# A change to a kernel

A Trainium2 kernel in raw Bass. Each change is traced through the code before it is run; then its result is given, and at the end why.

## The inputs

From the reference program:

~~~python
kernel_name = 'mk_seq_preln_d2_jaxref_r8_545c63'
~~~

The reference program's inputs, by name, type and shape:

~~~text
L0_attn_h_t: float32 [2, 1024, 128]
L0_attn_W_DQ: float32 [128, 32]
L0_attn_b_DQ: float32 [32]
L0_attn_W_UQ: float32 [32, 1024]
L0_attn_b_UQ: float32 [1024]
L0_attn_W_DKV: float32 [128, 32]
L0_attn_b_DKV: float32 [32]
L0_attn_W_UK: float32 [32, 1024]
L0_attn_b_UK: float32 [1024]
L0_attn_W_UV: float32 [32, 1024]
L0_attn_b_UV: float32 [1024]
L0_attn_W_QR: float32 [32, 256]
L0_attn_b_QR: float32 [256]
L0_attn_W_KR: float32 [128, 32]
L0_attn_b_KR: float32 [32]
L0_attn_W_O: float32 [1024, 128]
L0_attn_b_O: float32 [128]
L0_ffn_gate_w: float32 [8, 128]
L0_ffn_expert_gate: float32 [8, 352, 128]
L0_ffn_expert_up: float32 [8, 352, 128]
L0_ffn_expert_down: float32 [8, 128, 352]
L0_ffn_shared_gate: float32 [352, 128]
L0_ffn_shared_up: float32 [352, 128]
L0_ffn_shared_down: float32 [128, 352]
L1_attn_w_qkv: float32 [128, 384]
L1_attn_w_out: float32 [128, 128]
L1_ffn_Wr: float32 [128, 8]
L1_ffn_br: float32 [8]
L1_ffn_W1: float32 [8, 128, 128]
L1_ffn_b1: float32 [8, 128]
L1_ffn_W2: float32 [8, 128, 128]
L1_ffn_b2: float32 [8, 128]
~~~

## The kernel

This version passes the check below. Parts that the changes do not touch are left out, as marked.

~~~python
from contextlib import ExitStack
import numpy as np
import concourse.bass as bass
from concourse import mybir
ALU = mybir.AluOpType
ACT = mybir.ActivationFunctionType
AX_X = mybir.AxisListType.X
F32 = mybir.dt.float32
F32R = mybir.dt.float32r
BF16 = mybir.dt.bfloat16
I32 = mybir.dt.int32
P = 128
D = 128
B, S = 2, 1024
T = B * S
NT = T // P
TS = S // P
CH = 512
NCH = T // CH
TC = CH // P
# ... lines 21 to 27 left out
QH = S // CH
# ... lines 29 to 35 left out
TOPK = 2
NB = TS * TOPK + E0 - 1
# ... lines 38 to 45 left out
HG = 4
# ... lines 47 to 71 left out
def max_slots(u):
# ... lines 73 to 82 left out
    return [[p if p and p[0] < U0 else None for p in row] + [None] * (5 - len(row)) for row in slots]
# ... lines 84 to 94 left out
            parts = [((i0, 0, P), (i0 + 2, P, 3 * P)), ((i0 + 1, 0, 2 * P),), ((i0 + 3, 0, CH),)]
        else:
            parts = [((i, 0, CH),) for i in range(i0, i0 + TC)]
        tiles += [(r, c, p) for r in range(HG) for p in parts]
    return tiles
MX1 = [maxima1(u) for u in range(U1)]
MX1_FROM = [{(i0, c): [m[1] == c and m[2][0][0] // TC * TC == i0 for m in MX1[u]].index(True)
             for i0, c in ((TC, 1), (TC, 0), (0, 0))} for u in range(U1)]
MX1_END = [[sum(len(m[2]) for m in MX1[u][:s + 1]) for s in range(len(MX1[u]))] for u in range(U1)]
N_MX1, NMX1 = len(MX1[0]), MX1_END[0][-1]
MX1_SPLIT = [MX1_FROM[u][(0, 0) if half_of(u, 1) == 0 else (TC, 1)] for u in range(U1)]
def first_bank(s):
    if s < MX1_SPLIT[0]:
        return (6, 4, 5)[s % 3]
    return (0, 1, 6)[s % 3] if s < 32 else s % 2
BANK_BEFORE = [max([n for n in range(s) if first_bank(n) == first_bank(s)], default=None) for s in range(N_MX1)]
LAST_IN_CTX_BANK = max(s for s in range(N_MX1) if first_bank(s) == 6)
FIRST_AHEAD, SECOND_AHEAD = 18, 2
SPLIT1_STEP = (MX1_SPLIT[1] + HG - 1) // HG
def first_slot(u, place):
    if u:
        return MX1_SPLIT[u] + place + 2 * HG
    steps, rest = K1_SPLIT[0] * HG, (K1 - K1_SPLIT[0]) * HG
    if place < steps:
        return FIRST_AHEAD + (N_MX1 - FIRST_AHEAD) * place // steps
    return N_MX1 + SECOND_AHEAD + -(-(place - steps) * (N_MX1 - HG - SECOND_AHEAD) // rest)
NSTACK1 = 2 * (HG + 1)
STACK1_KEYS = {0: (1, 1, 0), 1: (1, 1, 2), 4: (2, 0, 0), 5: (2, 0, 2)}
FRONT_MIX, FRONT_STATS, FRONT_RSTD, FRONT_XN = ((28, 29), (33, 34)), (30, 35), ((31, 32), (36, 37)), (33, 38)
FRONT_TURN, FRONT_QKV = (33, 39), (34, 40)
FIRST_KEYS, FIRST_QUERIES, FIRST_MAX = 41, 43, 44
FIRST_KEY_COPIES = {41: (0, 1), 42: (2, 3)}
SECOND_TURN = {(0, 6, 1): 2, (1, 6, 0): 3}
# ... lines 128 to 134 stand in the diff
W_EXP1 = 3 * D + 1
OUT_TURN, OUT_MM = {(2, 0): 0, (2, 1): 1}, {(3, 1): 0, (4, 0): 1}
LAST_TURN, ROUTE_AT, CHOOSE_AT = {(6, 1): 0, (8, 0): 1}, (7, 0), (8, 1)
OUT_ADD_AT, ROUTE_DVE_AT = {3: 0, 4: 1}, 7
N_NORM = 2 * TC + 5 + 3 * NEWTON
class Steps:
    def __init__(self, sem):
        self.sem, self.n = sem, 0
    def mark(self, ins):
        ins.then_inc(self.sem, 1)
        self.n += 1
        return self.n
def build(nc, d, out):
    with ExitStack() as ctx:
        def sb(name, shape, dt=F32):
            return ctx.enter_context(nc.sbuf_tensor(name, shape, dt))
        def sem(name):
            return ctx.enter_context(nc.semaphore(name))
        ps = ctx.enter_context(nc.psum_tensor("ps", [P, 8, CH], F32))
        ps_wide, ps_pair, ps_ctx, ps_misc = ps[:, 0:4, :], ps[:, 4:6, :], ps[:, 6, :], ps[:, 7, :]
        MAX0_BANKS, TURN0_BANK, DEN_BANK, ST0_BANKS, CTX_BANK = (0, 1, 7), 2, 3, (4, 5), 6
        MAX1_BANKS, ST1_BANKS, TURN1_BANK = (0, 1), (2, 3, 4, 5), 7
        MAX0_BANKS_FIRST = (4, 5, 7)
        PREP_BANKS, VO_BANK, VO_BIAS_BANK, CKV_BANK, Z0_BANKS_FIRST = (0, 1), 6, 3, 1, (2, 3)
        XNT_BANKS, CQ_BANKS, KV_BANKS, TURN0_BANKS_FIRST = (4, 5, 0, 0), (6, 0, 6, 6), (7, 1, 2, 3), (4, 5, 2, 3)
        x = sb("x", [P, NT, D])
        xn = sb("xn", [P, NT, D])
        xs, ys = ([nc.dram_tensor(f"{n}{b}", (NQ * QUAD * P, D), F32, kind="Internal").ap() for b in range(B)]
                  for n in ("to_experts", "of_experts"))
        xnT = sb("xnT", [P, T])
        stats = sb("stats", [P, NT, 6])
        mv = sb("mv", [P, NT, 2])
        lnv = sb("lnv", [P, 5, NT])
# ... lines 168 to 195 left out
        key_stack1 = [stacks[:, i * HG * S:(i + 1) * HG * S].rearrange("p (r n) -> p r n", r=HG) for i in range(2)]
# ... lines 197 to 203 left out
        first_rows, last_rows = (xnT[:, i * S:(i + 1) * S].rearrange("p (t k n) -> p t k n", t=TC, k=TOPK) for i in range(2))
        moved_rows = xn[:, TS:NT, :].rearrange("p (t k) n -> p t k n", k=TOPK)
        gathered = [first_rows, moved_rows, first_rows, last_rows]
# ... lines 207 to 215 left out
        share = sb("share", [P, NT, TOPK])
# ... lines 217 to 223 left out
        slot_f = sb("slot_f", [P, TOPK, TS])
        slot_i = sb("slot_i", [P, B, TOPK, TS], I32)
        slot_n = sb("slot_n", [P, 3, TOPK, TS], I32)
# ... lines 227 to 248 left out
                    vo[:].rearrange("p c g n -> p (c g n)")]
        wr = sb("wr", [P, E1])
        br = sb("br", [1, E1])
        rt = wm[0:1, 3, 4 * D:4 * D + 6 * B * E1].rearrange("p (a b e) -> p a b e", a=6, b=B)
        rt64 = wm[0:1, 3, 0:2 * B * E1 * E1].rearrange("p (a b e j) -> p a b e j", a=2, b=B, e=E1)
        ecount = sb("ecount", [1, E1])
        idx_f = sb("idx_f", [1, B, 2])
        idx_i = sb("idx_i", [1, B, 2], I32)
        experts1 = wm[:, 0:E1, WCOLS - W_EXP1:WCOLS]
        chosen = wm[:, 4:4 + B * TOPK, 0:W_EXP1].rearrange("p (b k) n -> p b k n", b=B)
        half_b2 = wm[:, E0, 0:B * D].rearrange("p (b n) -> p b n", b=B)
        x_in = [sem(f"x_in{i}") for i in range(NCH)]
        w0_in, wm_in, w1_in, exp1_in, out_done = map(sem, ("w0_in", "wm_in", "w1_in", "exp1_in", "out_done"))
        proj_in, zmap_in, vo_in = map(sem, ("proj_in", "zmap_in", "vo_in"))
        consts = sem("consts")
        identr_ok, ones_ok, fixed = sem("identr_ok"), sem("ones_ok"), sem("fixed")
        rows_fixed = sem("rows_fixed")
        ln_stats, ln_aggr, ln_var, ln_root, ln_step, half_step, ln_xn, ln_turn, ln_xT = map(
            sem, ("ln_stats", "ln_aggr", "ln_var", "ln_root", "ln_step", "half_step", "ln_xn", "ln_turn", "ln_xT"))
        prep_mm, prep_done = sem("prep_mm"), sem("prep_done")
        cq_mm, cq_hi, cq_lo, kv_mm, kv_done, ckv_mm, ckv_done = map(
            sem, ("cq_mm", "cq_hi", "cq_lo", "kv_mm", "kv_done", "ckv_mm", "ckv_done"))
        cq_copied, ctx_T, rden_ok, pair_add, den_mm, bias_add = map(sem, ("rden_ok", "cq_copied", "ctx_T", "pair_add", "den_mm", "bias_add"))
        v_copied, ctx1_T, ctx1_turn = map(sem, ("v_copied", "ctx1_T", "ctx1_turn"))
        v_ones = sem("v_ones")
        z_mm, z_hi, z_lo, mx_neg_ok, mx_ok, mx1_ok = map(sem, ("z_mm", "z_hi", "z_lo", "mx_neg_ok", "mx_ok", "mx1_ok"))
        s_mm, max_done, m_split, m_turn, m_rows = map(sem, ("s_mm", "max_done", "m_split", "m_turn", "m_rows"))
        st_mm, exp_done, pv_mm, ctx_out = map(sem, ("st_mm", "exp_done", "pv_mm", "ctx_out"))
        o_mm, o_add = map(sem, ("o_mm", "o_add"))
        gate_mm, gate_step, gate_exp, gate_sub = map(sem, ("gate_mm", "gate_step", "gate_exp", "gate_sub"))
        chosen_in, count_mm, slot_ok, block_ok = map(sem, ("chosen_in", "count_mm", "slot_ok", "block_ok"))
        xs_zero, scattered = sem("xs_zero"), [sem(f"scattered{b}") for b in range(B)]
        x_load, y_store = ([sem(f"{n}{i}") for i in range(2)] for n in ("x_load", "y_store"))
# ... lines 282 to 288 stand in the diff
        w_early_ok, w_hi_ok, w_lo_ok = map(sem, ("w_early_ok", "w_hi_ok", "w_lo_ok"))
        norm_step, norm_xn, norm_turn, norm_xT = map(sem, ("norm_step", "norm_xn", "norm_turn", "norm_xT"))
        qkv_mm, qk_out, v_out = map(sem, ("qkv_mm", "qk_out", "v_out"))
        pool_rope_mul, pool_rope = map(sem, ("pool_rope_mul", "pool_rope"))
        staged, stack_turn, stacked = map(sem, ("staged", "stack_turn", "stacked"))
        keys_zero = [sem(f"keys_zero{i}") for i in range(2)]
        stage_fixed = sem("stage_fixed")
        s1_mm, max1_done, m1_split, m1_turn, m1_rows = map(
            sem, ("s1_mm", "max1_done", "m1_split", "m1_turn", "m1_rows"))
        st1_mm, masked1, exp1_done, pv1_mm, ctx1_out = map(sem, ("st1_mm", "masked1", "exp1_done", "pv1_mm", "ctx1_out"))
        o1_turn, o1_T, o1_mm, o1_add = map(sem, ("o1_turn", "o1_T", "o1_mm", "o1_add"))
        last_step, last_xn, last_turn, last_xT = map(sem, ("last_step", "last_xn", "last_turn", "last_xT"))
        rt_mm, rt_step, idx_ok, chosen_ok, b2_step, b2_add = map(
            sem, ("rt_mm", "rt_step", "idx_ok", "chosen_ok", "b2_step", "b2_add"))
        f_mm, gelu_done, y_mm, y_add = map(sem, ("f_mm", "gelu_done", "y_mm", "y_add"))
        N_CONST = 3
        def z_bank(u, k):
            return Z0_BANKS_FIRST[k % 2] if u == 0 or (u == 1 and k < 2) else TURN0_BANK
        def max_bank(u, n):
            return MAX0_BANKS_FIRST[n % 3] if u == 0 else MAX0_BANKS[((u - 1) * NMX0 + n) % 3]
        def turn_bank(u, k):
            return TURN0_BANKS_FIRST[k] if u == 0 else TURN0_BANK
        def pt0(k, i):
            return pt[:, HQ * (k % 2) + i, :]
        def sums(u, j):
            return pair_sum[j % 2 + (2 if u >= SUMS_MOVE else 0)]
        def half_rows(u, c):
            r0 = HP * DC * ((c + u) % 2)
            return slice(r0, r0 + HP * DC)
        def ctx_rows(pp, i):
            h, c = i // QH, i % QH
            g = HP * ((c + pp) % 2) + h
            return slice(DC * g, DC * (g + 1))
# ... lines 322 to 328 left out
        def key_piece(u, r, c):
            return first_stack[:, r, :] if u == c == 0 else key_stack1[u % 2][:, r, c * CH:(c + 1) * CH]
# ... lines 331 to 350 left out
        def _(sp):
# ... lines 352 to 358 left out
            for c in range(2, NCH):
# ... lines 360 to 372 left out
            def load(q):
                b, g = q // NQ, q % NQ
                if g == 0:
                    sp.wait_ge(scattered[b], 16 * TOPK * TS)
# ... lines 377 to 397 left out
            sp.wait_ge(ed_mm, NCH)
# ... lines 399 to 401 left out
            for c in range(NCH):
                sp.wait_ge(y_add, c + 1)
                sp.dma_start(od[c], x[:, c * TC:(c + 1) * TC, :]).then_inc(out_done, 16)
            sp.wait_ge(out_done, 16 * NCH)
        @block.gpsimd
        def _(pool):
# ... lines 408 to 431 left out
            for c in range(2, NCH):
# ... lines 433 to 471 left out
            pool.wait_ge(ln_turn, NCH)
            for u in range(U0):
                for j in range(NPAIR if u + 1 < U0 else 2):
                    if u + 1 < U0:
                        pair_adds(u, j)
                    elif j == 0:
                        early_low_weights()
                    if u and j == 1:
                        contexts_out(u - 1)
                    if j == 1 and u + 1 < U0:
                        low_max(u + 1)
                    if u == 0:
                        xc = x[:, j * TC:(j + 1) * TC, :]
                        nc.gpsimd.tensor_tensor(xc, xc, vo_bias[:].unsqueeze(1).broadcast_to([P, TC, D]),
                                                ALU.add).then_inc(bias_add, 1)
                    if u in (UH - 1, UH) and j < QH:
                        if j == 0:
                            pool.wait_ge(st_mm, u * TS * HQ)
                        copy_cq((u + 1) % 2, 1, j)
            def scatter(b):
                pool.wait_ge(slot_ok, b + 1)
                for k in range(TOPK):
                    for i in range(TS):
                        nc.gpsimd.indirect_dma_start(
                            xs[b], bass.IndirectOffsetOnAxis(ap=slot_i[:, b, k, i:i + 1], axis=0),
                            xn[:, b * TS + i, :], None).then_inc(scattered[b], 16)
            def gather(c, ts=range(TC)):
                b = c // QH
                if c % QH == 0:
                    for i in range(2):
                        pool.wait_ge(y_store[i], 16 * (b + 1) * NQ // 2)
                if c == 1:
                    pool.wait_ge(scattered[1], 16 * TOPK * TS)
                if c == 2:
                    pool.wait_ge(mix_add, TC * TOPK)
                if c == 3:
                    pool.wait_ge(eu_mm, 3 * NCH)
                for t in ts:
                    for k in range(TOPK):
                        i = c % QH * TC + t
                        nc.gpsimd.indirect_dma_start(
                            gathered[c][:, t, k, :], None, ys[b],
                            bass.IndirectOffsetOnAxis(ap=slot_i[:, b, k, i:i + 1], axis=0),
                            ).then_inc(gathered_in[c], 16)
            pool.wait_ge(xs_zero, 16 * B * (-(-NQ * QUAD * D // (TS * P))))
            scatter(0)
            nc.gpsimd.memset(first_stack[:, 0:HG, :].bitcast(F32), 0.0).then_inc(first_zero, 1)
            scatter(1)
            pool.wait_ge(prep_mm, 4)
            pool.wait_ge(den_mm, U0 * NPAIR)
            nc.gpsimd.memset(v1[:, :, :, :, DH:DH + 1], 1.0).then_inc(v_ones, 1)
            gather(0)
            gather(1)
            none = zero[:].unsqueeze(2).unsqueeze(3).broadcast_to([P, TS, HG, DH])
            def stage_keys(u, pp):
                if u >= 2:
                    pool.wait_ge(stack_turn, u * 4 - 5)
                stage(u, 0, kstage[pp], big[:, 1], (0, 8, 16))
            def stage_queries(u, pp):
                if u >= 2:
                    pool.wait_ge(m1_turn, u * 2 - 2)
                stage(u, 1, qstage[pp], big[:, 0], (0, 16, 8))
            def stage(u, n, dst, src, cols, ts=slice(0, TS), done=None):
                done = (u + 1) * 8 + 4 * n if done is None else done
                val = src.rearrange("p t b n -> p t (b n)")[:, ts, u * HG * DH:(u + 1) * HG * DH]
                raw = rawqk[:, n, ts].rearrange("p t (h w) -> p t h w", w=DH)
                pool.wait_ge(staged, done)
                nc.gpsimd.tensor_copy(rawqk[:, n, ts], val).then_inc(staged, 1)
                hi_a, hi_b, lo = (dst[:, ts, :, c:c + DH] for c in cols)
                pool.wait_ge(staged, done + 1)
                zeros = none[:, ts]
                nc.gpsimd.tensor_tensor(hi_a, raw, zeros, ALU.add).then_inc(staged, 1)
                if n == 1:
                    nc.gpsimd.memset(dst[:, ts, :, 3 * DH:3 * DH + 2].bitcast(F32), 0.0)
                nc.gpsimd.tensor_tensor(hi_b, raw, zeros, ALU.add).then_inc(staged, 1)
                pool.wait_ge(staged, done + 2)
                nc.gpsimd.tensor_tensor(lo, raw, hi_a.bitcast(F32), ALU.subtract).then_inc(staged, 1)
            def first_stage(c, n):
                ts = slice(c * TC, (c + 1) * TC)
                if n == 0:
                    stage(0, 0, kstage[0], big[:, 1], (0, 8, 16), ts, 8 * c)
                else:
                    stage(0, 1, qstage[0], big[:, 0], (0, 16, 8), ts, 8 * c + 4)
            def stage_values(u, pp):
                if u >= 2:
                    pool.wait_ge(pv1_mm, u * K1 - K1)
                nc.gpsimd.tensor_copy(v_cur[pp].rearrange("p t h w -> p t (h w)"),
                                      v1.rearrange("p t b h w -> p t (b h w)")
                                      [:, :, u * HG * (DH + 1):(u + 1) * HG * (DH + 1)]).then_inc(v_copied, 1)
            def mask(u, k):
                if DIAG1[u][k]:
                    pool.wait_ge(exp1_done, u * (2 * K1) + (2 * k + 2))
                for o, w in DIAG1[u][k]:
# ... lines 565 to 570 stand in the diff
                for t in range(TC):
                    nc.gpsimd.tensor_scalar(xn[:, t, :], x[:, c * TC + t, :], mv[:, c % 2 * TC + t, 0:1],
                                            norm[:, c % 2, 3, t:t + 1], ALU.subtract, ALU.mult).then_inc(norm_xn, 1)
            def pool_ropes(c, n):
                a, done = 1 - n, 2 * c + n
                i0, b, h = c % 2 * TC, c // 2, DH // 2
                qk = big[:, a, i0:i0 + TC, b, :].rearrange("p t (h w) -> p t h w", w=DH)
                space = xnT[:, c % 2 * S:(c % 2 + 1) * S] if c >= QH else half[:, 2 * a * CH:2 * (a + 1) * CH]
                scratch = space.rearrange("p (k t h w) -> p k t h w", k=2, t=TC, w=DH)
                ta, tb = scratch[:, 0], scratch[:, 1]
                def over_heads(tab, lo, hi):
# ... lines 582 to 588 stand in the diff
                nc.gpsimd.tensor_tensor(tb[:, :, :, 0:h], qk[:, :, :, h:DH], over_heads(sin, 0, h), ALU.mult).then_inc(pool_rope_mul, 1)
                nc.gpsimd.tensor_tensor(tb[:, :, :, h:DH], qk[:, :, :, 0:h], over_heads(sin, h, DH), ALU.mult).then_inc(pool_rope_mul, 1)
                pool.wait_ge(pool_rope_mul, 3 * (done + 1))
                nc.gpsimd.tensor_tensor(qk, ta, tb, ALU.add).then_inc(pool_rope, 1)
                pool.wait_ge(pool_rope, done + 1)
            pool.wait_ge(consts, N_CONST)
            pool.wait_ge(xs_zero, 16 * B * (-(-NQ * QUAD * D // (TS * P))))
            nc.gpsimd.memset(kstage[0][:, :, :, 3 * DH:3 * DH + 2].bitcast(F32), 1.0).then_inc(stage_fixed, 1)
            pool.wait_ge(stage_fixed, 1)
            for n in range(2):
                pool_ropes(0, n)
                first_stage(0, n)
            pool.wait_ge(x_turn, Q_ALL)
            nc.gpsimd.memset(kstage[1][:].bitcast(F32), 0.0).then_inc(stage_fixed, 1)
            for n in range(2):
                pool_ropes(1, n)
                first_stage(1, n)
            pool.wait_ge(v_out, TS)
            pool.wait_ge(v_ones, 1)
            stage_values(0, 0)
            pool.wait_ge(bu_mm, N_ALL)
            nc.gpsimd.memset(qstage[1][:].bitcast(F32), 0.0).then_inc(stage_fixed, 1)
            pool.wait_ge(stage_fixed, 3)
            nc.gpsimd.memset(kstage[1][:, :, :, 3 * DH:3 * DH + 2].bitcast(F32), 1.0).then_inc(stage_fixed, 1)
            pool.wait_ge(stage_fixed, 4)
# ... lines 614 to 625 stand in the diff
                    gather(3, [k - 3])
# ... lines 627 to 632 stand in the diff
                if u + 2 < U1 and u != U1 // B - 2:
                    stage_keys(u + 2, u % 2)
                for k in range(K1_SPLIT[u]):
                    mask(u, k)
                    if u == U1 // B - 2 and k == 0:
                        pool_ropes(3, 0)
                if u == U1 // B - 2:
                    stage_keys(u + 2, u % 2)
                    pool_ropes(3, 1)
                if u + 2 < U1:
                    stage_queries(u + 2, u % 2)
                if u + 1 < U1:
                    stage_values(u + 1, 1 - u % 2)
                if u == 1:
                    second_xn(3)
                    for n in range(2):
                        pool_ropes(2, n)
                for k in range(K1_SPLIT[u], K1):
                    mask(u, k)
            for b in range(B):
                pool.wait_ge(chosen_ok, TOPK * (b + 1))
                b2 = [chosen[:, b, k, 2 * D + 1:W_EXP1] for k in range(TOPK)]
                nc.gpsimd.tensor_tensor(half_b2[:, b], b2[0], b2[1], ALU.add).then_inc(b2_step, 1)
                pool.wait_ge(b2_step, 2 * b + 1)
                nc.gpsimd.tensor_scalar(half_b2[:, b], half_b2[:, b], 0.5, None, ALU.mult).then_inc(b2_step, 1)
                pool.wait_ge(b2_step, 2 * b + 2)
                for c in range(b * QH, (b + 1) * QH):
                    pool.wait_ge(last_xn, (c + 1) * TC)
                    xc = x[:, c * TC:(c + 1) * TC, :]
                    nc.gpsimd.tensor_tensor(xc, xc, half_b2[:, b].unsqueeze(1).broadcast_to([P, TC, D]),
                                            ALU.add).then_inc(b2_add, 1)
        @block.scalar
        def _(act):
# ... lines 666 to 723 left out
            def second_xnT(c):
                act.wait_ge(ln_turn, NCH + c + 1)
# ... lines 726 to 849 left out
            for i in range(N_ALL):
# ... lines 851 to 868 left out
                for c in range(NCH // B):
# ... lines 870 to 897 left out
            def choose(b):
# ... lines 899 to 901 left out
                for k in range(TOPK):
                    e = act.value_load(idx_i[0:1, b, k:k + 1], min_val=0, max_val=E1 - 1)
                    copy(chosen[:, b, k, :], experts1[:, bass.ds(e, 1), :].rearrange("p o n -> p (o n)")).then_inc(chosen_ok, 1)
            def gelu(c, k):
                if k == 0:
                    act.wait_ge(chosen_ok, TOPK * (c // QH + 1))
                act.wait_ge(f_mm, 2 * c + k + 1)
                if c == NCH - 1 and k == 0:
# ... lines 910 to 912 left out
            def first_unit1():
                for k in range(K1):
                    for g in range(2):
                        exps1(0, k, g, True)
                        if k == g == 0:
                            act.wait_ge(keys_zero[1], 1)
# ... lines 919 to 941 left out
            def unit1(u, pp, s=True, t=True):
                for k in range(K1):
                    for g in range(2):
# ... lines 945 to 951 left out
                        elif k in STACK1_KEYS:
# ... lines 953 to 980 left out
            copy(key_stack1[0][:, :, CH:S], zero[:].unsqueeze(2).broadcast_to([P, HG, CH])).then_inc(half_zero, 1)
# ... lines 982 to 1009 left out
        def _(pe):
# ... lines 1011 to 1066 left out
            def turn_max(u, k):
# ... lines 1068 to 1073 left out
                elif u:
# ... lines 1075 to 1127 left out
            def gate_logits(b, c):
                pe.wait_ge(ln_xT, NCH + 2 * b + (2 if b else c + 1))
# ... lines 1130 to 1145 left out
            def unit0(u, pp):
# ... lines 1147 to 1153 left out
                for k in range(TS):
# ... lines 1155 to 1163 left out
                    elif u:
# ... lines 1165 to 1205 left out
            for n in range(NMX0):
# ... lines 1207 to 1230 left out
                if n == 20:
                    pe.wait_ge(kv_done, NCH)
# ... lines 1233 to 1240 left out
            pe.wait_ge(cq_lo, NCH)
# ... lines 1242 to 1261 left out
            def shared_up(c, fs=range(3)):
                for f in fs:
# ... lines 1264 to 1270 left out
                    for bank, w0, done in ((gate_bank(n), 0, eg_mm), (up_bank(n), F0, eu_mm)):
                        mm(ps[0:m, bank, :], wm[:, E0, w0 + f * P:w0 + f * P + m], xnT[:, c * CH:(c + 1) * CH],
                           start=True, stop=True).then_inc(done, 1)
            def shared_down(c, ts=range(TC)):
# ... lines 1275 to 1277 left out
                elif c == 2:
# ... lines 1279 to 1291 left out
            for c in range(2, NCH):
# ... lines 1293 to 1301 left out
            def front_turn(c):
                pe.wait_ge(norm_xn, c * TC + TC)
                if c == 0:
                    pe.wait_ge(moe_add, B + 1)
# ... lines 1306 to 1324 left out
            def turn_stack(u, pp, n, before):
# ... lines 1326 to 1328 left out
                elif n < 2:
# ... lines 1330 to 1336 left out
            def block_up(n):
# ... lines 1338 to 1343 left out
                for bank, w0, done in ((n % 2, 0, bg_mm), (2 + n % 2, F0, bu_mm)):
# ... lines 1345 to 1348 left out
                    mm(o, lo, whi, start=False, stop=True).then_inc(done, 1)
# ... lines 1350 to 1365 left out
            def scores_max1(u, pp, s):
# ... lines 1367 to 1369 left out
                if u == 0 and s == MX1_SPLIT[0]:
                    pe.wait_ge(stacked, NSTACK1)
                    pe.wait_ge(silu_done, 3 * NCH)
# ... lines 1373 to 1383 left out
                elif s >= 2:
                    pe.wait_ge(max1_done, u * NMX1 + MX1_END[u][s - 2])
                elif u:
# ... lines 1387 to 1397 left out
            for i in range(N_ALL):
# ... lines 1399 to 1403 left out
                if i == 0:
                    pe.wait_ge(moe_add, B)
# ... lines 1406 to 1422 left out
                for c in range(NCH // B):
# ... lines 1424 to 1437 left out
            def turn_max1(u, pp, n, before):
                pe.wait_ge(m1_split, u * 4 + (2 * n + 2))
# ... lines 1440 to 1494 left out
            def maxima_piece(u, pp, s, k, r):
                for n in range(first_slot(u, HG * k + r), first_slot(u, HG * k + r + 1)):
                    if n < N_MX1:
                        scores_max1(u, pp, n)
                    elif s:
# ... lines 1500 to 1526 left out
            def hidden(c, k):
                if k == 0:
                    pe.wait_ge(last_xT, c + 1 if c else QH)
                    pe.wait_ge(chosen_ok, TOPK * (c // QH + 1))
# ... lines 1531 to 1534 left out
            def expert_out(c, ts=range(TC)):
# ... lines 1536 to 1539 left out
                for t in ts:
                    for k in range(TOPK):
                        ins = mm(ps[:, Y_BANKS[c % 2], t * P:(t + 1) * P], gelu_pt(c, k)[:, t * P:(t + 1) * P],
                                 chosen[:, c // QH, k, D:2 * D], start=(k == 0), stop=(k == TOPK - 1))
# ... lines 1544 to 1581 left out
            def unit1(u, pp, s=True, t=True):
                for k in range(K1):
                    for r in range(HG):
# ... lines 1585 to 1590 left out
                        elif k == 0 and s:
# ... lines 1592 to 1660 left out
        def _(dve):
# ... lines 1662 to 1771 left out
            def add_output1(c):
                dve.wait_ge(o_mm, c + 1)
                if c == 0:
                    dve.wait_ge(bias_add, NCH)
                xc = x[:, c * TC:(c + 1) * TC, :].rearrange("p t n -> p (t n)")
                v.tensor_tensor(xc, ps[:, OUT_BANKS[c], :], xc, ALU.add).then_inc(o_add, 1)
# ... lines 1778 to 1921 left out
            def slots(b):
# ... lines 1923 to 1940 left out
                for k in range(TOPK):
# ... lines 1942 to 1946 left out
                row, block, quad = (slot_n[:, j] for j in range(3))
                n = gs.mark(v.tensor_copy(row, slot_f[:]))
                dve.wait_ge(gate_step, n)
                gs.mark(v.tensor_scalar(block, row, 7, None, ALU.logical_shift_right))
                n = gs.mark(v.tensor_scalar(quad, row, 9, None, ALU.logical_shift_right))
# ... lines 1952 to 1971 left out
            def shares(b):
                ts = slice(b * TS, (b + 1) * TS)
                for k in range(TOPK):
# ... lines 1975 to 1977 left out
                    n = gs.mark(v.tensor_reduce(share[:, ts, k], g8[:, 1, ts], AX_X, ALU.add))
                    dve.wait_ge(gate_step, n)
                n = gs.mark(v.tensor_reduce(g1[:, 1, ts], share[:, ts, :], AX_X, ALU.add))
# ... lines 1981 to 1985 left out
                gs.mark(v.tensor_tensor(share[:, ts, :], share[:, ts, :], over(g1[:, 3, ts], TOPK), ALU.mult))
# ... lines 1987 to 1991 left out
            def shared_add(c):
                dve.wait_ge(ed_mm, c + 1)
                xc = x[:, c * TC:(c + 1) * TC, :].rearrange("p t n -> p (t n)")
                v.tensor_tensor(xc, ps[:, DOWN_BANKS[c], :], xc, ALU.add).then_inc(moe_add, 1)
            dve.wait_ge(w0_in, 16 * W0_LOADS)
            probabilities(0)
            probabilities_normed(0)
            ranks(0, 0)
            last_sums(2)
            ranks(0, 1)
            slots(0)
            last_sums(3)
            block_experts(0)
            last_context(U0 - 1)
            shared_hidden(0, 0)
            shared_hidden(0, 1)
            for n, e in enumerate(LATE_EXPERTS):
                dve.wait_ge(w_hi_ok, n + 1)
                low_weights(e)
            for c in range(2, NCH):
                add_output1(c)
                second_stats(c * TC, (c + 1) * TC)
                shared_hidden(0 if c == 2 else 1, 2 if c == 2 else 0)
            half_var(1, 1)
            quick_estimate(1)
            shared_hidden(1, 1)
            quick_newton(1)
            shared_hidden(1, 2)
            quick_newton(1)
            quick_newton(1)
            dve.wait_ge(half_step, hs.n)
            norm_chunk(2)
            norm_chunk(3)
            shared_add(0)
            shared_add(1)
            probabilities(1)
# ... lines 2028 to 2034 stand in the diff
                    dve.wait_ge(mix_add, c * TC * TOPK + t + 1)
                xc = x[:, c * TC + t, :]
                v.scalar_tensor_tensor(out=xc, in0=gathered[c][:, t, k, :], scalar=share[:, c * TC + t, k:k + 1],
                                       in1=xc, op0=ALU.mult, op1=ALU.add).then_inc(mix_add, 1)
            def norm_op(c, n):
                i, n0, t0 = c % 2, c * N_NORM, c % 2 * TC
# ... lines 2041 to 2047 stand in the diff
                    v.bn_stats(stats[:, t0 + n, :], x[:, c * TC + n, :]).then_inc(norm_step, 1)
                elif n == TC:
                    v.tensor_copy(tmp, stats[:, t0:t0 + TC, 0]).then_inc(norm_step, 1)
                elif n < m:
                    t = t0 + n - TC - 1
                    v.bn_aggr(mv[:, t, :], stats[:, t, :]).then_inc(norm_step, 1)
                elif n == m:
                    v.tensor_scalar(var, mv[:, t0:t0 + TC, 1], EPS, None, ALU.add).then_inc(norm_step, 1)
                elif n == m + 1:
                    v.tensor_scalar(neg, var, -0.5, None, ALU.mult).then_inc(norm_step, 1)
                elif n == m + 2:
                    v.tensor_scalar(bits, var.bitcast(I32), 1, None, ALU.logical_shift_right).then_inc(norm_step, 1)
                elif n == m + 3:
                    v.tensor_scalar(r.bitcast(I32), bits, -1.0, float(0x5F3759DF), ALU.mult, ALU.add).then_inc(norm_step, 1)
                elif (n - m - 4) % 3 == 0:
                    v.tensor_tensor(tmp, r, r, ALU.mult).then_inc(norm_step, 1)
                elif (n - m - 4) % 3 == 1:
                    v.tensor_tensor(tmp, tmp, neg, ALU.mult).then_inc(norm_step, 1)
                else:
                    v.scalar_tensor_tensor(out=r, in0=tmp, scalar=1.5, in1=r, op0=ALU.add, op1=ALU.mult).then_inc(norm_step, 1)
            def front_mix(c, k):
                for t in range(TC):
                    mix(c, k, t)
            def front_stats(c):
                for n in range(2 * TC + 1):
                    norm_op(c, n)
            def front_rstd(c, part):
                middle = N_NORM - 2 * NEWTON
# ... lines 2076 to 2085 stand in the diff
                    dve.wait_ge(scattered[0], 16 * TOPK * TS)
                else:
                    dve.wait_ge(norm_turn, c)
                for t in range(TC):
                    v.tensor_scalar(xn[:, t, :], x[:, c * TC + t, :], mv[:, c * TC + t, 0:1], norm[:, c, 3, t:t + 1],
                                    ALU.subtract, ALU.mult).then_inc(norm_xn, 1)
            def front_qkv(t):
                bank = ps[:, FRONT_BANKS[1], :]
                dve.wait_ge(qkv_mm, TC + t + 1)
                v.tensor_copy(v1[:, TC + t, 0, :, 0:DH], bank[:, 2 * D:3 * D].rearrange("p (h w) -> p h w", w=DH)).then_inc(v_out, 1)
                v.tensor_copy(big[:, :, TC + t, 0, :], bank[:, 0:2 * D].rearrange("p (k n) -> p k n", k=2)).then_inc(qk_out, 1)
            def first_keys(r):
                dve.wait_ge(stack_turn, 1)
                rows = slice(RS * r, RS * (r + 1))
                v.tensor_copy(first_stack[rows, r, :], ps[rows, TURN1_BANK, :]).then_inc(stacked, 1)
            def first_queries():
                dve.wait_ge(stack_turn, 2)
                v.tensor_copy(first_stack[:, HG, :], ps[:, TURN1_BANK, :]).then_inc(stacked, 1)
            def block_x_lo(q):
                dve.wait_ge(xs_hi_ok, q + 1)
                w = QUADS[q % NQ] * P
                v.tensor_tensor(xs_lo[q % 2][:, 0:w], ps[:, XT_BANK, 0:w], xs_hi[q % 2][:, 0:w].bitcast(F32),
                                ALU.subtract).then_inc(xs_lo_ok, 1)
            def block_hidden(n):
                dve.wait_ge(bsilu, n + 1)
                dve.wait_ge(bu_mm, n + 1)
                v.tensor_tensor(pt[:, 2 + n % 2, 0:F0], ps[:, 2 + n % 2, 0:F0], pt[:, n % 2, 0:F0],
                                ALU.mult).then_inc(bh_done, 1)
            block_x_lo(0)
            probabilities_normed(1)
            block_hidden(0)
            for i in range(N_ALL):
                if i not in SHARED_AT:
# ... lines 2119 to 2140 left out
                for c in range(NCH // B):
# ... lines 2142 to 2165 left out
                    dst = (mx if i < TC else mx_part)[pp][:, n:n + 1]
                    tile = ps[:, max1_bank(u, s), o:o + w]
                    if c == i // TC:
                        v.tensor_tensor_reduce(tile, tile, later[:, CH - w:CH], 1.0, NEG, ALU.add, ALU.max,
                                               dst).then_inc(max1_done, 1)
                    else:
                        v.tensor_reduce(dst, tile, AX_X, ALU.max).then_inc(max1_done, 1)
            def split_max1(u, pp, n):
                dve.wait_ge(max1_done, u * NMX1 + (NMX1 if n else MX1_END[u][MX1_SPLIT[u] - 1]))
                t0 = half_of(u, n) * TC
                if t0:
                    part = mx_part[pp][:].rearrange("p (r t c) -> p r t c", r=HG, c=2)
                    v.tensor_tensor(mx[pp][:].rearrange("p (r t) -> p r t", r=HG)[:, :, TC:TS], part[:, :, :, 0],
                                    part[:, :, :, 1], ALU.max).then_inc(mx1_ok, 1)
                    dve.wait_ge(mx1_ok, u + 1)
                m = mx[pp][:].rearrange("p (r t) -> p t r", r=HG)[:, t0:t0 + TC, :]
                hi, lo = (qstage[pp][:, t0:t0 + TC, :, 3 * DH + i] for i in range(2))
                v.tensor_scalar(hi, m, -1.0, None, ALU.mult).then_inc(m1_split, 1)
                dve.wait_ge(m1_split, u * 4 + (2 * n + 1))
                v.scalar_tensor_tensor(out=lo, in0=m, scalar=-1.0, in1=hi.bitcast(F32), op0=ALU.mult,
                                       op1=ALU.subtract).then_inc(m1_split, 1)
            def contexts_out1(u, n):
                c = half_of(u, n)
                dve.wait_ge(ctx1_turn, u * 2 + (n + 1))
                a = ps[:, TURN1_BANK, :].rearrange("p (t r n) -> p t r n", t=TC, r=HG)
                r = rden[:].rearrange("p (t r) -> p t r", r=HG)
                v.reciprocal(r, a[:, :, :, DH]).then_inc(ctx1_out, 1)
                dve.wait_ge(ctx1_out, u * 4 + (2 * n + 1))
                dst = ao.rearrange("p t b n -> p t (b n)")[:, c * TC:(c + 1) * TC, bass.ds(u * (HG * DH), HG * DH)] \
                    .rearrange("p t (r w) -> p t r w", w=DH)
                v.tensor_tensor(dst, a[:, :, :, 0:DH], r.unsqueeze(3).broadcast_to([P, TC, HG, DH]),
                                ALU.mult).then_inc(ctx1_out, 1)
            def second_front_at(u, place):
# ... lines 2199 to 2205 stand in the diff
                    for r in range(HG):
                        for n in range(first_slot(u, HG * k + r), first_slot(u, HG * k + r + 1)):
                            if u == 0 and n == N_MX1:
                                split_max1(u, pp, 1)
                            if n < N_MX1:
                                maximum1(u, pp, n)
                            elif s:
                                maximum1(u + 1, 1 - pp, n - N_MX1)
                        second_front_at(u, HG * k + r)
                    if u and k == 0:
                        split_max1(u, pp, 1)
                    if k == (SPLIT1_STEP if u else K1 - 2) and s:
                        split_max1(u + 1, 1 - pp, 0)
                    if k == 2 and u:
                        contexts_out1(u - 1, 1)
                    if k == K1 - 2:
                        contexts_out1(u, 0)
                    if u == U1 - 1 and k in OUT_ADD_AT:
                        add_output2(OUT_ADD_AT[k])
                        last_norm(OUT_ADD_AT[k])
                    if u == U1 - 1 and k == ROUTE_DVE_AT:
                        route1(0)
            ls, rs = Steps(last_step), Steps(rt_step)
            def add_output2(c):
                dve.wait_ge(o1_mm, c + 1)
                xc = x[:, c * TC:(c + 1) * TC, :].rearrange("p t n -> p (t n)")
                v.tensor_tensor(xc, ps[:, OUT1_BANKS[c], :], xc, ALU.add).then_inc(o1_add, 1)
                dve.wait_ge(o1_add, c + 1)
                for t in range(c * TC, (c + 1) * TC):
                    n = ls.mark(v.bn_stats(stats[:, t, :], x[:, t, :]))
                dve.wait_ge(last_step, n)
                for t in range(c * TC, (c + 1) * TC):
                    ls.mark(v.bn_aggr(mv[:, t, :], stats[:, t, :]))
# ... lines 2239 to 2259 left out
            def route1(b):
                s_r, rank, pick = rt[:, 0, b, :], rt[:, 1, b, :], [rt[:, 2 + k, b, :] for k in range(TOPK)]
# ... lines 2262 to 2275 left out
                for k in range(TOPK):
# ... lines 2277 to 2279 left out
                for k in range(TOPK):
# ... lines 2281 to 2283 left out
            def add_expert(c):
                dve.wait_ge(b2_add, c + 1)
                dve.wait_ge(y_mm, c + 1)
                xc = x[:, c * TC:(c + 1) * TC, :].rearrange("p t n -> p (t n)")
                v.scalar_tensor_tensor(out=xc, in0=ps[:, Y_BANKS[c % 2], :], scalar=0.5, in1=xc,
# ... lines 2289 to 2369 left out
~~~

## The check

Each version is built for the chip and then run in the instruction-level simulator with its race detector on. The run must end, and the outputs must be finite and agree with the reference within bounds. A version can fail by a data race, a semaphore race, a deadlock, NaN or inf, wrong values, a read of memory that it has not written, or a refusal by the build. The simulator fills memory that was never written with NaN and refuses most reads of bytes that still belong to an earlier tile.

## Change 1, to the kernel above

~~~diff
--- before.py
+++ after.py
@@ -128,7 +128,7 @@
 SECOND_QKV = {(0, 7, 1): (2, 0), (0, 8, 0): (2, 1), (0, 9, 1): (2, 2), (1, 1, 1): (2, 3),
               (1, 6, 1): (3, 0), (1, 7, 1): (3, 1), (1, 8, 0): (3, 2), (1, 9, 1): (3, 3)}
 SHARED_AT = {NB - 1: 2, N_ALL - 1: 3}
-SECOND_FRONT = {2: (14, 3), 3: (33, 2)}
+SECOND_FRONT = {2: (14, 3), 3: (37, 2)}
 EARLY_EXPERTS, LATE_EXPERTS = (0, 3, 6, 7), (1, 2, 4, 5)
 RANKS_AT, COUNTS_AT, SLOTS_AT, EXPERTS_AT, SHARES_AT = (0, 1), 2, 3, 4, (5, 6)
 NEWTON = 3
@@ -282,7 +282,7 @@
         x_turn, xs_hi_ok, xs_lo_ok = map(sem, ("x_turn", "xs_hi_ok", "xs_lo_ok"))
         bg_mm, bu_mm, bsilu, bh_done, bh_turn, bh_T, by_mm, by_ok = map(
             sem, ("bg_mm", "bu_mm", "bsilu", "bh_done", "bh_turn", "bh_T", "by_mm", "by_ok"))
-        gathered_in, mix_add = [sem(f"gathered{c}") for c in range(NCH)], sem("mix_add")
+        gathered_in, mix_add, second_add = [sem(f"gathered{c}") for c in range(NCH)], sem("mix_add"), sem("second_add")
         eg_mm, eu_mm, silu_done, h_done, ed_mm, moe_add = map(
             sem, ("eg_mm", "eu_mm", "silu_done", "h_done", "ed_mm", "moe_add"))
         first_zero, half_zero = sem("first_zero"), sem("half_zero")
@@ -565,6 +565,16 @@
                     block = pt[:, 4 * (k % 2):4 * (k % 2) + HG, o:o + P]
                     nc.gpsimd.affine_select(block, block, [[0, HG], [1, P]], ALU.is_ge, 0.0, base=0,
                                             channel_multiplier=-1).then_inc(masked1, 1)
+            def second_mix(c, ts=range(TC)):
+                pool.wait_ge(gathered_in[c], 16 * (ts[-1] + 1) * TOPK)
+                pool.wait_ge(moe_add, NCH)
+                for k in range(TOPK):
+                    for t in ts:
+                        if k:
+                            pool.wait_ge(second_add, ((c - QH) * TC + ts[0]) * TOPK + t - ts[0] + 1)
+                        xc = x[:, c * TC + t, :]
+                        nc.gpsimd.scalar_tensor_tensor(out=xc, in0=gathered[c][:, t, k, :], scalar=share[:, c * TC + t, k:k + 1],
+                                                       in1=xc, op0=ALU.mult, op1=ALU.add).then_inc(second_add, 1)
             def second_xn(c):
                 pool.wait_ge(norm_step, (c + 1) * N_NORM)
                 pool.wait_ge(norm_turn, c)
@@ -582,7 +592,7 @@
                     return tab[:, i0:i0 + TC, lo:hi].unsqueeze(2).broadcast_to([P, TC, H1, hi - lo])
                 pool.wait_ge(qk_out, c * TC + TC)
                 if c >= QH:
-                    pool.wait_ge(mix_add, (c + 1) * TC * TOPK)
+                    pool.wait_ge(second_add, (c - 1) * TC * TOPK)
                 else:
                     pool.wait_ge(w1_in, 16 * W1_LOADS)
                 nc.gpsimd.tensor_tensor(ta, qk, over_heads(cos, 0, DH), ALU.mult).then_inc(pool_rope_mul, 1)
@@ -614,12 +624,16 @@
             stage_keys(1, 1)
             stage_queries(1, 1)
             stage_values(1, 1)
+            pool.wait_ge(m1_split, 2)
             nc.gpsimd.memset(key_stack1[1].rearrange("p r n -> p (r n)").bitcast(F32), 0.0).then_inc(keys_zero[1], 1)
-            nc.gpsimd.memset(key_stack1[0][:, :, 0:CH].bitcast(F32), 0.0).then_inc(keys_zero[0], 1)
+            gather(2, range(2))
             for k in range(7):
                 mask(0, k)
-                if k < 3:
-                    gather(2, [(0,), (1,), (2, 3)][k])
+                if k == 3:
+                    nc.gpsimd.memset(key_stack1[0][:, :, 0:CH].bitcast(F32), 0.0).then_inc(keys_zero[0], 1)
+                if 1 <= k < 3:
+                    gather(2, [k + 1])
+                    second_mix(2, range(2 * k - 2, 2 * k))
                 if k == 3:
                     stage_keys(2, 0)
                 if k >= 3:
@@ -627,6 +641,7 @@
                 if k == 5:
                     second_xn(2)
             stage_queries(2, 0)
+            second_mix(3)
             for k in range(7, K1):
                 mask(0, k)
             for u in range(1, U1):
@@ -2028,7 +2043,7 @@
             def mix(c, k, t):
                 if k == 0 and t == 0:
                     dve.wait_ge(gathered_in[c], 16 * TC * TOPK)
-                    dve.wait_ge(moe_add, NCH if c >= 2 else B)
+                    dve.wait_ge(moe_add, B)
                     if c == 0:
                         dve.wait_ge(gate_step, gs.n)
                 if k:
@@ -2041,7 +2056,7 @@
                 var, neg, tmp, r = (norm[:, i, k, :] for k in range(4))
                 bits, m = norm_bits[:, i, :], 2 * TC + 1
                 if n == 0:
-                    dve.wait_ge(mix_add, (c + 1) * TC * TOPK)
+                    dve.wait_ge(*((second_add, (c - 1) * TC * TOPK) if c >= QH else (mix_add, (c + 1) * TC * TOPK)))
                 if n == TC or n == m or n > m and n != m + 2:
                     dve.wait_ge(norm_step, n0 + n)
                 if n < TC:
@@ -2076,10 +2091,8 @@
                 for n in range(middle, N_NORM) if part else range(2 * TC + 1, middle):
                     norm_op(c, n)
             def second_front(c, n):
-                if n < TOPK * TC:
-                    mix(c, n // TC, n % TC)
-                elif n < TOPK * TC + N_NORM:
-                    norm_op(c, n - TOPK * TC)
+                if n < N_NORM:
+                    norm_op(c, n)
             def front_xn(c):
                 dve.wait_ge(norm_step, c * N_NORM + N_NORM)
                 if c == 0:
@@ -2199,7 +2212,7 @@
                 for c, (first, n) in SECOND_FRONT.items():
                     for m in range(n):
                         at = (u * HG * K1 + place - first) * n + m
-                        if 0 <= at < TOPK * TC + N_NORM:
+                        if 0 <= at < N_NORM:
                             second_front(c, at)
             def unit1(u, pp, s):
                 for k in range(K1):
~~~

### Trace

1. Hunks in order.
- `SECOND_FRONT` starts chunk 3 at place 37 instead of 33.
- New semaphore `second_add`.
- New Pool function `second_mix`, which reads `gathered[c]` (halves of `xnT`) and `share`, and updates `x`.
- `pool_ropes` for c >= 2 waits on `second_add`.
- Pool's unit 0 gains a wait on `m1_split`. `gather(2, range(2))` moves ahead of the masks, the memset of `key_stack1[0]` moves to k == 3, and `second_mix(2, ...)` runs at k = 1, 2.
- `second_mix(3)` is added after `stage_queries(2, 0)`.
- `mix` waits for `moe_add` B only.
- `norm_op` n == 0 selects its semaphore by chunk.
- `second_front` drops the mixes, and its bound becomes `N_NORM`.

2. Place arithmetic. NEWTON = 3 and TC = 4, so `N_NORM = 2 * TC + 5 + 3 * NEWTON` = 22. Chunk 2 at 3 per place from 14 takes 8 places, 14 to 21. Chunk 3 at 2 per place from 37 takes 11 places, 37 to 47. Before, chunk 3 had 30 items from 33, also ending at 47. The end of the normalisation does not move.

3. `second_add` counts. `second_mix(2, range(0, 2))` increments 4 times, `range(2, 4)` 4 more, and `second_mix(3)` 8 more.
- First half, k=1: base (0·4+0)·2 = 0, waits 1 and 2.
- Second half: base 2·2 = 4, waits 5 and 6.
- Chunk 3: base 4·2 = 8, waits 9 to 12.

Each second addition to a tile waits for the first addition to that same tile, so the read-modify-write on `x` is ordered. `norm_op` waits 8 for chunk 2 and 16 for chunk 3, and `pool_ropes` waits the same. The totals agree.

4. Does `share` reach Pool complete? DVE's `shares(1)` writes it. `mix(0, 0, 0)` waits `gate_step, gs.n` on DVE at FRONT_MIX step 28, well after SHARES_AT (5, 6). `shared_add(3)` comes after the loop over `N_ALL`. Provided `shares(1)` is emitted in that loop before step 28 (its call is left out), that wait precedes the fourth `moe_add`. Pool's `pool.wait_ge(moe_add, NCH)` then covers `share` and the `x` additions of chunks 2 and 3. The lowered wait in `mix` is harmless, because printed DVE mixing now concerns chunks 0 and 1.

5. Can the new orders block? DVE at place 14 (k = 3, r = 2) waits for `second_add` 8, which Pool gives after `mask(0, 2)`. That mask needs `exp1_done` 6 at most, work from earlier steps. `second_xn(2)` at k == 5 needs chunk 2's norms, which end at place 21, also k = 5. `second_mix(3)` comes after k = 6, and DVE asks for it at place 37, k = 9. The new `m1_split` 2 wait needs the first `split_max1(0, ...)`. Its call is left out, but its inputs `qstage[0]` and the maxima do not come from Pool instructions after this point in the printed lines. ACT's `keys_zero[1]` wait follows its first exponentials, which Pool does not hold up here. No cycle is visible. Left-out readers of `mix_add` above 16 cannot be excluded or assumed.

6. The memset of `key_stack1[0][:, :, 0:CH]` moves to k == 3 of unit 0. Unit 0 reads chunk 0 from `first_stack` (`if u == c == 0`), and the low half of stack 0 next holds unit 2's keys, stacked in unit 1. No wait on `keys_zero[0]` is printed. Nothing printed needs it sooner.

7. Operands of `nc.gpsimd.scalar_tensor_tensor`: `x`, `gathered[c]`, `share` are SBUF fp32, and the scalar is [P, 1]. No PSUM is touched, which the Trainium skill's GPSIMD page would forbid. That page does not say whether this opcode exists on Pool, so a refusal stays possible but unsupported.

8. Gathers against the `gathered_in` waits. `gather` gives each row DMA `.then_inc(gathered_in[c], 16)`, two DMAs per tile.
- Before the loop: `gather(2, range(2))` issues 4 DMAs, worth 64. Nothing waits for them.
- k = 0: only `mask(0, 0)`.
- k = 1: `mask(0, 1)`, then `gather(2, [k + 1])` issues tile 2, 2 more DMAs, worth 32. Then `second_mix(2, range(0, 2))` executes `pool.wait_ge(gathered_in[c], 16 * (ts[-1] + 1) * TOPK)` = 16·2·2 = 64.

So 96 can arrive, and 64 is asked. Is anything between the two gathers holding tile 2 until tiles 0 and 1 have landed? The repeated waits inside `gather` are `y_store` and `mix_add`, neither about tiles 0 and 1 of chunk 2 having landed. `mask` waits on `exp1_done`. None observes `gathered_in[2]`.

9. Does issue order on one Pool queue rescue it? The Trainium skill's DMA page says a DMA's 16 engines finish independently, that nothing orders DMAs across them, and that two DMAs in flight on one semaphore let an intermediate wait pass on the later one's increments. For example, tile 2's 32 plus 32 of tiles 0 and 1's 64 make 64, while part of tile 0 or 1 has not landed. The wait can be met by different increments, and the following `scalar_tensor_tensor` reads `gathered[2][:, 0, 0, :]`, possibly stale.

10. The other waits on this semaphore family. At k = 2, tile 3 is gathered first and the wait is 16·4·2 = 128, the whole count: sound. `second_mix(3)` also waits 128, all of chunk 3. The old `mix` waited `16 * TC * TOPK` = 128 and never a part. Only the wait of 64 is exposed.

11. Weighing. Counts, places and `share` ordering hold. The fault is the wait for 64 on `gathered_in[2]` with tile 2's two DMAs already in flight. It exists on every schedule as an ambiguous wait, and its consequence is an unordered read of `xnT`. The semaphore ambiguity is met first, before any wrong number. The rescue would be a checker that takes one Pool queue as completing in order. The forecast is a semaphore race.

Verdict before the run: it fails with a semaphore race (chance of passing: 25 in 100).

### Result

The version was refused by the build.

~~~text
ValueError: I-794: Engine Pool is invalid for TensorScalarPtr instruction. Must be DVE. A scalar_tensor_tensor runs only on the Vector engine (DVE), and the compiler refuses the program. Use nc.vector.scalar_tensor_tensor
  line 2380, in kernel: build(nc, d, out)
  line 406, in build: @block.gpsimd
  line 636, in _: second_mix(2, range(2 * k - 2, 2 * k))
  line 576, in second_mix: nc.gpsimd.scalar_tensor_tensor(out=xc, in0=gathered[c][:, t, k, :], scalar=share[:, c * TC + t, k:k + 1],
~~~

## Trying a fix

I-794 refuses `nc.gpsimd.scalar_tensor_tensor` in `second_mix`: the opcode runs only on DVE, a possibility step 7 left open. It stops at the first call, `second_mix(2, range(2 * k - 2, 2 * k))`; `second_mix(3)` uses the same line. Keeping the mixing on Pool needs a product and a sum with a wait between them. Pool already runs `tensor_tensor` with broadcast operands, so `share` can be broadcast over `D`. The build stopped before any run, so step 8's slip remains: 4 gathers worth 64 plus tile 2's 32 are issued before the wait for 64. Mixing tiles 0 and 1 before gathering tiles 2 and 3 leaves exactly 64 outstanding at that wait; the later waits ask for the full 128.

~~~diff
--- before.py
+++ after.py
@@ -284,4 +284,5 @@
             sem, ("bg_mm", "bu_mm", "bsilu", "bh_done", "bh_turn", "bh_T", "by_mm", "by_ok"))
         gathered_in, mix_add, second_add = [sem(f"gathered{c}") for c in range(NCH)], sem("mix_add"), sem("second_add")
+        second_scale = sem("second_scale")
         eg_mm, eu_mm, silu_done, h_done, ed_mm, moe_add = map(
             sem, ("eg_mm", "eu_mm", "silu_done", "h_done", "ed_mm", "moe_add"))
@@ -566,7 +567,11 @@
                     nc.gpsimd.affine_select(block, block, [[0, HG], [1, P]], ALU.is_ge, 0.0, base=0,
                                             channel_multiplier=-1).then_inc(masked1, 1)
+            scaled = Steps(second_scale)
             def second_mix(c, ts=range(TC)):
                 pool.wait_ge(gathered_in[c], 16 * (ts[-1] + 1) * TOPK)
                 pool.wait_ge(moe_add, NCH)
+                rows = gathered[c][:, ts[0]:ts[-1] + 1, :, :]
+                parts = share[:, c * TC + ts[0]:c * TC + ts[-1] + 1, :].unsqueeze(3).broadcast_to([P, len(ts), TOPK, D])
+                pool.wait_ge(second_scale, scaled.mark(nc.gpsimd.tensor_tensor(rows, rows, parts, ALU.mult)))
                 for k in range(TOPK):
                     for t in ts:
@@ -574,6 +579,5 @@
                             pool.wait_ge(second_add, ((c - QH) * TC + ts[0]) * TOPK + t - ts[0] + 1)
                         xc = x[:, c * TC + t, :]
-                        nc.gpsimd.scalar_tensor_tensor(out=xc, in0=gathered[c][:, t, k, :], scalar=share[:, c * TC + t, k:k + 1],
-                                                       in1=xc, op0=ALU.mult, op1=ALU.add).then_inc(second_add, 1)
+                        nc.gpsimd.tensor_tensor(xc, xc, gathered[c][:, t, k, :], ALU.add).then_inc(second_add, 1)
             def second_xn(c):
                 pool.wait_ge(norm_step, (c + 1) * N_NORM)
@@ -633,6 +637,7 @@
                     nc.gpsimd.memset(key_stack1[0][:, :, 0:CH].bitcast(F32), 0.0).then_inc(keys_zero[0], 1)
                 if 1 <= k < 3:
-                    gather(2, [k + 1])
                     second_mix(2, range(2 * k - 2, 2 * k))
+                if k == 1:
+                    gather(2, range(2, TC))
                 if k == 3:
                     stage_keys(2, 0)
~~~

Pool now gets only `tensor_tensor`, and each product is waited for on `second_scale` (1, 2, 3) before its sums. `second_add` keeps its totals of 8 and 16, so the readers' waits still agree. The wait for 64 has only 64 issued before it. The new risk is one more semaphore; left-out waits could still hide a deadlock. The printed lines show no such conflict, so passing is more likely than not. Chance of passing: 72 in 100.

The patched version passed the check.

The pass confirms that `tensor_tensor` products and sums build on Pool and that the counts agree; the patched version was not run on a chip. The patch cures the refusal and keeps the mixing on Pool. It gives up issuing tile 2's gathers before the first mix, while tile 3's now go out one step earlier. The reordered gathers were not tested alone, so the need for them is not proven by a run.

## Why change 1 failed

The deciding rule comes from the message: a `scalar_tensor_tensor`, here a tensor times a scalar plus a second tensor, runs only on the Vector engine. Operand memory, shapes and semaphore values play no part in the refusal. Before the change the same operation stood in `mix` as `v.scalar_tensor_tensor`, and `second_front` called it for chunks 2 and 3, so its engine made it legal.

On a chip. The build refuses this version, so no program exists and nothing reaches a chip.

The trace in hindsight. Step 7 went wrong. It checked memory, dtype and the [P, 1] scalar, then left the opcode as "a refusal stays possible but unsupported". The printed code gave a strong hint: every other printed `scalar_tensor_tensor` is issued by `v`, in `mix`, `norm_op`, `split_max1` and `add_expert`. Pool's printed arithmetic and masking are `tensor_scalar`, `tensor_tensor`, `tensor_copy`, `memset` and `affine_select`. `second_xn` already gives Pool pointer scalars through `tensor_scalar`, so the scalar was no obstacle. That pattern suggests the limit; the rule itself is the message's.

Step 11 ranked the semaphore first, though a refused build comes before any run.

Steps 8 to 10 describe an ambiguous wait: 64 asked of `gathered_in[2]` while 96 can arrive. By the DMA page's warning about DMAs that share a semaphore the reasoning holds, but the build stopped first, so no run showed it. In the patched version tiles 2 and 3 are gathered after the wait for 64, so their increments are ordered after it and are safe. The counts in steps 2 and 3 recount correctly.

To carry over. When work moves from the Vector engine to Pool, check each opcode for legality on Pool before its ordering; `scalar_tensor_tensor` is refused there, while a product and a sum as two `tensor_tensor` instructions build. The wait between them orders the sum after the product; the build does not ask for it.
